# Row-maximum negation of the first head group moved into the last expert tiles, and the closing divide/merge/project sequence reordered

A Trainium2 kernel in raw Bass, reviewed for correctness before it was run.

## The reference

~~~python
import numpy as np
import jax
import jax.numpy as jnp
def _softmax(x, axis=-1):
    return jax.nn.softmax(x, axis=axis)
def _gelu(x):
    return jax.nn.gelu(x, approximate=True)
def _silu(x):
    return jax.nn.silu(x)
def _sigmoid(x):
    return jax.nn.sigmoid(x)
def _layernorm(x, axis=-1, eps=1e-05):
    m = jnp.mean(x, axis=axis, keepdims=True)
    v = jnp.var(x, axis=axis, keepdims=True)
    return (x - m) / jnp.sqrt(v + eps)
def _scatter_add(tgt, idx, src, axis=0):
    return tgt.at[idx].add(src)
def _segment_sum(src, seg, n):
    return jax.ops.segment_sum(src, seg, n)
kernel_name = 'mk_prb_d1_jaxref_r8_bf320b'
def setup_inputs(seed: int=0):
    np.random.seed(seed)
    _w = jnp.asarray
    def _L0_attn_setup():
        import jax, jax.numpy as jnp
        import numpy as np
        B, S, D, H = (2, 256, 256, 16)
        HD = D // H
        NEG = jnp.float32(-1000000000.0)
        key = jax.random.key(seed)
        ks = jax.random.split(key, 6)
        slopes = np.array([2 ** (-8.0 * (i + 1) / H) for i in range(H)], dtype=np.float32)
        return {'hidden_states': jax.random.normal(ks[0], (B, S, D), jnp.float32), 'qkv_w': jax.random.normal(ks[1], (3 * D, D), jnp.float32) * (1.0 / np.sqrt(D)), 'qkv_b': jax.random.normal(ks[2], (3 * D,), jnp.float32) * 0.01, 'out_w': jax.random.normal(ks[3], (D, D), jnp.float32) * (1.0 / np.sqrt(D)), 'out_b': jax.random.normal(ks[4], (D,), jnp.float32) * 0.01, 'alibi_slopes': jnp.asarray(slopes)}
    _L0_attn_in = _L0_attn_setup()
    def _L0_ffn_setup():
        import jax, jax.numpy as jnp
        import numpy as np
        B, S, H = (1, 128, 256)
        F = 128
        E = 16
        K = 2
        NS = 1
        ROUTE_SCALE = 1.0
        key = jax.random.key(seed)
        ks = jax.random.split(key, 8)
        def w(k, shape, fan_in):
            return jax.random.normal(k, shape, jnp.float32) * fan_in ** (-0.5)
        return {'hidden_states': jax.random.normal(ks[0], (B, S, H), jnp.float32), 'gate_w': w(ks[1], (H, E), H), 'expert_bias': jnp.zeros((E,), jnp.float32), 'shared_gate_w': w(ks[2], (H, F * NS), H), 'shared_up_w': w(ks[3], (H, F * NS), H), 'shared_down_w': w(ks[4], (F * NS, H), F * NS), 'experts_gate_up': w(ks[5], (E, H, 2 * F), H), 'experts_down': w(ks[6], (E, F, H), F)}
    _L0_ffn_in = _L0_ffn_setup()
    _d = {'L0_attn_hidden_states': _L0_attn_in['hidden_states'], 'L0_attn_qkv_w': _L0_attn_in['qkv_w'], 'L0_attn_qkv_b': _L0_attn_in['qkv_b'], 'L0_attn_out_w': _L0_attn_in['out_w'], 'L0_attn_out_b': _L0_attn_in['out_b'], 'L0_attn_alibi_slopes': _L0_attn_in['alibi_slopes'], 'L0_ffn_gate_w': _L0_ffn_in['gate_w'], 'L0_ffn_expert_bias': _L0_ffn_in['expert_bias'], 'L0_ffn_shared_gate_w': _L0_ffn_in['shared_gate_w'], 'L0_ffn_shared_up_w': _L0_ffn_in['shared_up_w'], 'L0_ffn_shared_down_w': _L0_ffn_in['shared_down_w'], 'L0_ffn_experts_gate_up': _L0_ffn_in['experts_gate_up'], 'L0_ffn_experts_down': _L0_ffn_in['experts_down']}
    _x0 = _d['L0_attn_hidden_states']
    _d['L0_attn_hidden_states'] = jax.random.normal(jax.random.fold_in(jax.random.key(seed), 1), (2, 1024, 256), dtype=_x0.dtype)
    del _x0
    return _d
def reference(L0_attn_hidden_states, L0_attn_qkv_w, L0_attn_qkv_b, L0_attn_out_w, L0_attn_out_b, L0_attn_alibi_slopes, L0_ffn_gate_w, L0_ffn_expert_bias, L0_ffn_shared_gate_w, L0_ffn_shared_up_w, L0_ffn_shared_down_w, L0_ffn_experts_gate_up, L0_ffn_experts_down):
    def _L0_attn_ref(hidden_states, qkv_w, qkv_b, out_w, out_b, alibi_slopes):
        import jax, jax.numpy as jnp
        import numpy as np
        B, S, D, H = (2, 256, 256, 16)
        HD = D // H
        NEG = jnp.float32(-1000000000.0)
        b, s, d = hidden_states.shape
        qkv = hidden_states @ qkv_w.T + qkv_b
        q, k, v = jnp.split(qkv, 3, axis=-1)
        q = q.reshape(b, s, H, HD)
        k = k.reshape(b, s, H, HD)
        v = v.reshape(b, s, H, HD)
        scale = 1.0 / np.sqrt(HD)
        scores = jnp.einsum('bqhd,bkhd->bhqk', q, k) * scale
        pos = jnp.arange(s)
        rel = (pos[None, :] - pos[:, None]).astype(jnp.float32)
        bias = alibi_slopes[:, None, None] * rel
        causal = pos[None, :] <= pos[:, None]
        scores = jnp.where(causal[None, None], scores + bias[None], NEG)
        attn = jax.nn.softmax(scores, axis=-1)
        out = jnp.einsum('bhqk,bkhd->bqhd', attn, v).reshape(b, s, d)
        out = out @ out_w.T + out_b
        return out
    def _L0_ffn_ref(hidden_states, gate_w, expert_bias, shared_gate_w, shared_up_w, shared_down_w, experts_gate_up, experts_down):
        import jax, jax.numpy as jnp
        import numpy as np
        B, S, H = (1, 128, 256)
        F = 128
        E = 16
        K = 2
        NS = 1
        ROUTE_SCALE = 1.0
        b, s, h = hidden_states.shape
        x = hidden_states.reshape(-1, h)
        T = x.shape[0]
        router_logits = (x @ gate_w).astype(jnp.float32)
        scores = jax.nn.sigmoid(router_logits)
        _, selected = jax.lax.top_k(scores + expert_bias[None, :], K)
        top_scores = jnp.take_along_axis(scores, selected, axis=1)
        top_scores = top_scores / (top_scores.sum(-1, keepdims=True) + 1e-20)
        top_scores = top_scores * ROUTE_SCALE
        shared = jax.nn.silu(x @ shared_gate_w) * (x @ shared_up_w) @ shared_down_w
        comb = jnp.zeros((T, E), jnp.float32).at[jnp.arange(T)[:, None], selected].add(top_scores)
        routed = jnp.zeros_like(x)
        for e in range(E):
            gu = x @ experts_gate_up[e]
            g, u = jnp.split(gu, 2, axis=-1)
            routed = routed + comb[:, e:e + 1] * (jax.nn.silu(g) * u @ experts_down[e])
        return (shared + routed).reshape(b, s, h)
    x = L0_attn_hidden_states
    xn = _layernorm(x, axis=-1)
    x = x + _L0_attn_ref(xn, L0_attn_qkv_w, L0_attn_qkv_b, L0_attn_out_w, L0_attn_out_b, L0_attn_alibi_slopes) + _L0_ffn_ref(xn, L0_ffn_gate_w, L0_ffn_expert_bias, L0_ffn_shared_gate_w, L0_ffn_shared_up_w, L0_ffn_shared_down_w, L0_ffn_experts_gate_up, L0_ffn_experts_down)
    return x
_drawn_inputs = setup_inputs
def setup_inputs(seed=0):
    import zlib
    import numpy as np
    out = dict(_drawn_inputs(seed))
    spreads = {'L0_ffn_expert_bias': (0.0, 0.1)}
    factors = {'L0_attn_qkv_b': 5.958, 'L0_attn_out_b': 7.617}
    for name, (base, spread) in spreads.items():
        noise = np.random.default_rng([zlib.crc32(name.encode()), seed]).standard_normal(out[name].shape)
        drawn = base * np.exp(spread * noise) if base else spread * noise
        out[name] = jnp.asarray(drawn.astype(out[name].dtype))
    for name, factor in factors.items():
        out[name] = (out[name] * factor).astype(out[name].dtype)
    return out
~~~

## The kernel before

This version passed the check below.

Parts that the change does not touch are left out, as marked.

~~~python
from contextlib import ExitStack
import numpy as np
import concourse.bass as bass
import concourse.mybir as mybir
F32 = mybir.dt.float32
F32R = mybir.dt.float32r
BF16 = mybir.dt.bfloat16
I32 = mybir.dt.int32
ALU = mybir.AluOpType
ACT = mybir.ActivationFunctionType
AX = mybir.AxisListType
P = 128
B, S, D, H = 2, 1024, 256, 16
HD = D // H
T = B * S
TT = T // P
KC = D // P
HG = 4
E, F, K_TOP = 16, 128, 2
NT = (K_TOP * T + E * (P - 1)) // P + 1
NT = -(-NT // (4 * HG)) * (4 * HG)
NTH = NT // HG
SLOTS = NT * P
NG = B * H // HG
QT = S // P
CH = 512
NEG = -1.0e30
LN_EPS = 1e-5
Q_PARTS = (0, 0, 0, 1, 1, 2)
K_PARTS = (0, 1, 2, 0, 1, 0)
AUX0 = 6 * HD
N_ALIBI = 12
N0 = AUX0 + N_ALIBI
K_MAX = N0
K_EXP = N0 + 3
N_AUX = K_EXP - AUX0
AUXP = H // 2 * N_AUX
STEPS = [(qc, kb) for qc in range(2) for kb in range(4 * qc + 4)]
NS = len(STEPS)
def max_pieces():
    out = [(0, 0, 4), (1, 0, 2), (1, 2, 2)]
    for qt in range(2, QT):
        out += [(qt, j, 1) for j in range(HG)]
    return out
PIECES = max_pieces()
NP = len(PIECES) + 1
NBUF = 4
RING = 6
EARLY = 3
def schedule():
    items = [("exp", s, j) for s in range(NS) for j in range(HG)]
    exp_cost = [CH - max(0, STEPS[s][1] * P - STEPS[s][0] * CH) + 230 for _, s, _ in items]
    pieces = []
    for (ahead, ps), (start, end) in WINDOWS:
        cost = [(1 + PIECES[p][0]) * P * PIECES[p][2] + 200 if p < NP - 1 else 100 for p in ps]
        pieces += [(start + (end - start) * sum(cost[:n]) / sum(cost), ahead, p) for n, p in enumerate(ps)]
    pieces.sort()
    out, now = [], 0
    for item, cost in zip(items, exp_cost):
        out.append(item)
        if item[2] == OUT_AFTER:
            out.append(("out", item[1]))
        now += cost / sum(exp_cost)
        while pieces and pieces[0][0] <= now:
            out.append(("max", *pieces.pop(0)[1:]))
    return out + [("max", *x[1:]) for x in pieces]
FIRST_HALF = 11
WINDOWS = [((1, range(EARLY, FIRST_HALF)), (0.0, 0.18)), ((1, range(FIRST_HALF, NP)), (0.2, 0.8)),
           ((2, range(EARLY)), (0.84, 0.98))]
OUT_AFTER = 3
ORDER = schedule()
FIRST_AT = [(q * NTH + NTH // 2) // QT for q in range(QT)]
FIRST_HEAD_AT = [NTH - QT + q for q in range(QT)]
FINAL = [("divide", (g, half)) for g in range(NG // 2) for half in range(2)]
for t, x in enumerate((g, half) for g in range(NG // 2, NG - 1) for half in range(2)):
    FINAL += [("project", t), ("divide", x)]
FINAL += [("last", 0), ("last", 1), ("project", QT - 2), ("project", QT - 1)]
BESIDE = len(FINAL)
FINAL += [("project", QT), ("last", 2), ("project", QT + 1), ("project", QT + 2), ("last", 3)]
FINAL += [("project", t) for t in range(QT + 3, 2 * QT)]
MERGED = [x for kind, x in FINAL if kind == "last" or kind == "divide" and x[0] % 2]
SUMS_AT = NG
def constants():
    bf = mybir.dt.np(BF16)
    k = np.arange(P)
    above = np.where(k[None, :] > k[:, None], NEG, 0.0)
    pos = np.arange(S)
    a, b, one = pos // 8 * 8, pos % 8, np.ones(S)
    tq = np.stack([one, a, one, b] * 3 + [one] * 3)
    tk = np.stack([a, one, b, one] * 3 + [one] * 3)
    coef = np.zeros((N_AUX, 2, 4), np.float32)
    for r in range(N_ALIBI):
        if r % 2 == 0:
            coef[r, 0, r // 4] = 1
            coef[r, 1, 3] = 1
        else:
            coef[r, 0, 3] = 1
            coef[r, 1, r // 4] = -1
    coef[N_ALIBI:, 1, 3] = 1
    e = np.arange(E)
    row = np.concatenate([E - e, (e[None, :] < e[:, None]).ravel(), np.tile(P * e, E), np.repeat(np.arange(NT), E)])
    sel = np.stack([(k[None, :] // 32 == np.arange(3 * HG)[:, None] % HG) & (k[None, :] % 32 // HD == par)
                    for par in range(2)], 1).astype(bf)
    perm = np.zeros((P, P), np.float32)
    perm[k, k // (P // 2) * (P // 2) + k % HD * HG + k // HD % HG] = 1
    lower = (k[:, None] < k[None, :]).astype(np.float32)
    return {
        "c_ident": np.eye(P, dtype=np.float32),
        "c_perm": perm,
        "c_bf": np.concatenate([np.eye(P), above, above.T, lower, np.ones((P, P))], 1).astype(bf),
        "c_pos": np.tile(np.concatenate([tq, tk], 1), (H // 2, 1)).astype(bf),
        "c_coef": np.tile(coef.reshape(N_AUX, 8), (H // 2, 1)),
        "c_sel": sel.reshape(3 * HG, 2 * P),
        "c_last": np.concatenate([(k[:, None] == k[None, :] // 32 * 32), (k[:, None] % 32 >= HD)], 1).astype(np.float32),
        "c_row": row.astype(np.float32),
    }
def build(nc, x, qkv_w, qkv_b, out_w, out_b, slopes, gate_w, ebias, sg_w, su_w, sd_w, e_gu, e_dn,
          c_ident, c_perm, c_bf, c_pos, c_coef, c_sel, c_last, c_row, y):
    ctx = ExitStack()
    with ctx:
        def sb(name, shape, dt=F32):
            return ctx.enter_context(nc.sbuf_tensor(name, shape, dt))
        def sem(name):
            return ctx.enter_context(nc.semaphore(name))
# ... lines 125 to 141 left out
        ps = ctx.enter_context(nc.psum_tensor("ps", [P, 8 * CH], F32))
        with nc.sbuf_tensor("xh", [P, KC, T], F32R) as xh, nc.sbuf_tensor("xl", [P, KC, T], F32R) as xl:
# ... lines 144 to 146 left out
        with ExitStack() as early:
            def tmp(name, shape, dt=F32):
                return early.enter_context(nc.sbuf_tensor(name, shape, dt))
            xn = tmp("xn", [P, TT, D])
            with ExitStack() as first:
                parts = first.enter_context(nc.sbuf_tensor("parts", [P, RING, 3, CH], BF16))
                part_r = first.enter_context(nc.sbuf_tensor("part_r", [P, 2, CH], F32))
# ... lines 154 to 192 left out
            with ExitStack() as first:
                te_h = first.enter_context(nc.sbuf_tensor("te_h", [P, 2, F], F32))
                hh = first.enter_context(nc.sbuf_tensor("hh", [P, 2, F], F32))
            with nc.sbuf_tensor("logits_t", [E, T], F32) as logits_t:
# ... lines 197 to 199 left out
            with ExitStack() as first:
                def now(name, shape, dt=F32):
                    return first.enter_context(nc.sbuf_tensor(name, shape, dt))
# ... lines 203 to 217 left out
        k_buf = [ks[:, 0], ks[:, 1], qk2[:, 1], qk3[:, 1]]
        def bank(n, w=CH, m=P):
            return ps[0:m, n * CH:n * CH + w]
        idb = cbf[:, 0:P]
        mask_q = cbf[:, P:2 * P]
        mask_k = cbf[:, 2 * P:3 * P]
        qkd = nc.dram_tensor("qk_parts", [2, 3, NG, HD, HG, S], BF16, kind="Internal").ap()
        auxd = nc.dram_tensor("aux_rows", [2, NG, HG, N_AUX, S], BF16, kind="Internal").ap()
        xsd = nc.dram_tensor("sorted_tokens", [SLOTS, D], F32, kind="Internal").ap()
        ysd = nc.dram_tensor("sorted_outputs", [SLOTS, D], F32, kind="Internal").ap()
# ... lines 228 to 310 left out
        JOBS = ([("w", kc, c) for kc in range(KC) for c in range(3)] + [("x", n, 0) for n in range(TT // 2)]
# ... lines 312 to 318 left out
        RANKS_AFTER = 6
        PLACE_AFTER = 2
        QKJ = [n for n, j in enumerate(JOBS) if j[0] == "qk"]
        NJ, NQK = len(JOBS), len(QKJ)
        HI_OF = [sum(j[0] in ("w", "x", "qk") for j in JOBS[:n + 1]) for n in range(NJ)]
        OUT_BANK = 3
        EXP_CREDIT, PV_CREDIT, MX_CREDIT = 3, 2, 2
        DMA = 16
        N_CONST = 11
        E_LATE = -(-(RING * 3 * CH * 2 + 2 * CH * 4) // (KC * 2 * F * 4))
        LOADS = 8
        SC = HD ** -0.5
        ROW_PIECES = [(side, t0, n) for side in range(2) for t0, n in ((0, 3), (3, 2), (5, 1), (AUX0, 0))]
        def load_piece(queue, g, piece):
# ... lines 333 to 344 left out
            else:
                src = qkd[1, 0:n, g:g + 1].rearrange("n g d j s -> (g d) n j s")
            queue.dma_start(dst[HD * t0:HD * (t0 + n), :, :], src).then_inc(done, DMA)
        @block.sync
        def _(sp):
# ... lines 350 to 353 left out
            for dst, src in ((cbf, c_bf), (pos_t, c_pos), (coef_t, c_coef), (sel, c_sel), (last_sel, c_last)):
                sp.dma_start(dst[:, :], src).then_inc(s_c, DMA)
            for half in range(2):
                heads = slopes[half * H // 2:(half + 1) * H // 2].rearrange("(h o) -> h o", o=1)
# ... lines 358 to 406 left out
                load_tile(k, k)
            sp.wait_ge(s_g1, 4)
            sp.wait_ge(s_free, NJ)
            def store_neg(g, par):
                sp.wait_ge(s_n, g + 1)
                for r in range(3):
                    sp.dma_start(q_buf[g % NBUF][N0 + r:N0 + r + 1, :, :].rearrange("o j (t c) -> o (j t) c", c=P),
                                 nr[:, par, r, :]).then_inc(s_nl[par], DMA)
            def next_tile(k, u):
                sp.wait_ge(s_hxt, k - 3)
                load_tile(k, u)
            for k in range(4, 7):
                next_tile(k, k % 4)
            for k in range(NT - 8):
                next_tile(k + 7, (k + 3) % 4)
                store_tile(k, k % 4)
                if k < (NBUF - 1) * LOADS:
                    load_piece(sp, 1 + k // LOADS, k % LOADS)
            next_tile(NT - 1, 3)
            for k in range(NT - 8, NT):
                store_tile(k, k % 4)
            store_neg(0, 0)
            for side in range(2):
                sp.dma_start(auxd[side, NG // 2:].rearrange("g j r s -> (g j r) s"),
                             auxd[side, 0:NG // 2].rearrange("g j r s -> (g j r) s")).then_inc(s_aux2, DMA)
            sp.wait_ge(s_aux2, 2 * DMA)
            for g in range(NG):
                if g + 1 < NG:
                    store_neg(g + 1, (g + 1) % 2)
                if g + NBUF < NG:
                    sp.wait_ge(s_st, (g + 1) * (HG * NS))
                    for piece in range(LOADS):
                        load_piece(sp, g + NBUF, piece)
            def rows_of_sums(g):
                for k in range(3):
                    sp.dma_start(inv[HG * k:HG * (k + 1), g, :].rearrange("j (c s) -> j c s", s=HG * S // P),
                                 sums_p[:, k, g, :]).then_inc(s_invd[g], DMA)
            sp.wait_ge(s_rec, 1)
            for g in range(NG - 2):
                rows_of_sums(g)
            sp.wait_ge(s_rec, 2)
            rows_of_sums(NG - 2)
            yv = y.rearrange("b (t p) d -> p (b t) d", p=P)
            for t in range(TT):
                sp.wait_ge(s_inv, FINAL.index(("project", t)) + 1)
                sp.dma_start(yv[:, t, :], x_sb[:, t, :]).then_inc(s_y, DMA)
            sp.wait_ge(s_y, DMA * TT)
        @block.gpsimd
        def _(pool):
# ... lines 456 to 471 left out
            link(g_.tensor_copy(sl[:, 0, :], slope_in[:, :]))
            link(g_.tensor_tensor(slr[:, 1, :], slope_in[:, :], sl[:, 0, :], ALU.subtract))
            link(g_.tensor_copy(sl[:, 1, :], slr[:, 1, :]))
            link(g_.tensor_tensor(slr[:, 2, :], slr[:, 1, :], sl[:, 1, :], ALU.subtract))
# ... lines 476 to 482 left out
            for n in range(4):
                side, half = n // 2, n % 2
                g_.tensor_scalar(aux[:, n, :], pos_t[:, side * S:(side + 1) * S], cq[:, side, half:half + 1], None,
                                ALU.mult).then_inc(s_aux, 1)
            pool.wait_ge(s_slot, 1)
            pool.wait_ge(s_clear, NT // 4 * DMA)
            for t in range(TT):
                for k in range(K_TOP):
                    g_.indirect_dma_start(out=xsd, out_offset=bass.IndirectOffsetOnAxis(ap=slot_i[:, k, t:t + 1], axis=0),
                                          in_=xn[:, t, :], in_offset=None).then_inc(s_scat, DMA)
            def copy_v(g, par):
                g_.tensor_copy(vg[:, par, :, :, HD * par:HD * (par + 1)],
# ... lines 495 to 510 left out
            for u in range(4):
                pool.wait_ge(s_ys[u], NT // 4 * DMA)
            def copy_next(g):
                pool.wait_ge(s_pv, PV_CREDIT + (g + 1) * NS)
# ... lines 515 to 550 left out
        def _(act):
            sc = nc.scalar
            act.dma_start(ident[:, :], c_ident).then_inc(s_id, DMA)
            act.dma_start(perm[:, :], c_perm).then_inc(s_id, DMA)
            act.dma_start(gw[:, :, :], gate_w.rearrange("(c p) e -> p c e", p=P)).then_inc(s_ws, DMA)
            act.dma_start(ws[:, :, 0, :], sg_w.rearrange("(c p) f -> p c f", p=P)).then_inc(s_ws, DMA)
            act.dma_start(ws[:, :, 1, :], su_w.rearrange("(c p) f -> p c f", p=P)).then_inc(s_ws, DMA)
            def high(n):
# ... lines 559 to 562 left out
                if kind == "w":
                    sc.activation(wh[:, a, b * D:(b + 1) * D], src[:, 0:D], ACT.Copy,
                                  scale=SC if b == 0 else 1.0).then_inc(s_hi, 1)
                elif kind == "x":
                    dst = xh[:, :, 2 * a * P:(2 * a + 2) * P].rearrange("p c (t n) -> p t c n", n=P)
                    sc.activation(dst, src.rearrange("p (t c n) -> p t c n", t=2, c=KC), ACT.Copy).then_inc(s_hi, 1)
                elif kind == "r":
                    sc.activation(prob[:, :, :], src[:, 0:TT * E].rearrange("p (t e) -> p t e", e=E), ACT.Exp,
                                  scale=-1.0).then_inc(s_prob, 1)
                elif kind == "qk":
# ... lines 573 to 575 left out
                    if i >= RING:
                        act.wait_ge(s_parts[i % RING], DMA * (i // RING))
                    sc.activation(parts[:, i % RING, 0, :], src, ACT.Identity, bias=qkb[:, a:a + 1]).then_inc(s_hi, 1)
                    if i:
                        middle(i - 1)
# ... lines 581 to 604 left out
            for c in range(4):
                act.wait_ge(s_g1, c + 1)
                if c >= 2:
                    act.wait_ge(s_h, c - 1)
                sc.activation(th[:, c % 2, :], bank(2 * c), ACT.Tanh, scale=0.5).then_inc(s_th, 1)
            def evacuate_tokens(k):
                act.wait_ge(s_hxt, k + 1)
                sc.activation(hx[:, (k + 1) % 2, 1:, :], bank((k + 1) % 2)[:, P:(1 + KC) * P].rearrange(
                    "p (c n) -> p c n", n=P), ACT.Copy).then_inc(s_hx, 1)
            def tile_tanh(k, v):
                act.wait_ge(s_gu, k + 1)
                sc.activation(te_h[:, v, :], bank(2 + v, F), ACT.Tanh, scale=0.5).then_inc(s_tt, 1)
            def tile_step(k, u, left):
                act.wait_ge(s_hxt, k + 4)
# ... lines 619 to 635 left out
            def exps(g, s, par):
                qc, kb = STEPS[s]
                lo = max(0, kb * P - qc * CH)
                for j in range(HG):
                    n = HG * s + j
                    act.wait_ge(s_st, g * (HG * NS) + n + 1)
                    if j == 0 and g * NS + s >= 4:
                        act.wait_ge(s_pv, PV_CREDIT + g * NS + s - 3)
                    sc.activation(pt[:, s % 4, j, lo:CH], bank(n % 3)[:, lo:CH], ACT.Exp).then_inc(s_exp, 1)
            def evacuate(g, qc):
                if g == 0 and qc == 0:
                    for stored in s_ys:
                        act.wait_ge(stored, NT // 4 * DMA)
                act.wait_ge(s_pv, PV_CREDIT + g * NS + (4 if qc == 0 else NS))
                sc.activation(ot[:, bass.ds(g, 1), qc * CH:(qc + 1) * CH].rearrange("p g s -> p (g s)"),
                              bank(OUT_BANK), ACT.Copy).then_inc(s_ev, 1)
            def pair(g):
                for s in range(2 * NS):
# ... lines 654 to 663 left out
        def _(dve):
            v = nc.vector
            v.memset(mx[:, :, :], 0.0).then_inc(s_mxf, MX_CREDIT)
            def statistics(q):
                dve.wait_ge(s_x[q], DMA)
# ... lines 669 to 673 left out
            def normalise(q):
# ... lines 675 to 677 left out
                if q >= 2:
                    v.scalar_tensor_tensor(shift[:, 4 * q:4 * q + 4], mv[:, 4 * q:4 * q + 4, 0], -1.0,
                                           rstd[:, 4 * q:4 * q + 4], ALU.mult, ALU.mult).then_inc(s_shift, 1)
                    return
                for t in range(4 * q, 4 * q + 4):
                    v.tensor_scalar(xn[:, t, :], x_sb[:, t, :], mv[:, t, 0:1], rstd[:, t:t + 1],
                                    ALU.subtract, ALU.mult).then_inc(s_xn, 1)
            def last_part(i):
                dve.wait_ge(s_mid, i + 1)
                v.tensor_tensor(parts[:, i % RING, 2, :], part_r[:, i % 2, :], parts[:, i % RING, 1, :],
                                ALU.subtract).then_inc(s_res, 1)
            def low(n):
                kind, a, b = JOBS[n]
                dve.wait_ge(s_job, n + 1)
                src = bank(n % 8)
                if kind == "w":
                    dve.wait_ge(s_hi, HI_OF[n])
                    v.scalar_tensor_tensor(wl[:, a, b * D:(b + 1) * D], src[:, 0:D], SC if b == 0 else 1.0,
                                           wh[:, a, b * D:(b + 1) * D], ALU.mult, ALU.subtract).then_inc(s_free, 1)
                elif kind == "o":
                    v.tensor_copy(wo_t[:, :, a * P:(a + 1) * P],
                                  src[:, 0:KC * P].rearrange("p (g n) -> p g n", n=P)).then_inc(s_free, 1)
                elif kind == "b":
                    v.tensor_scalar(qkb[:, 0:2], src[:, 0:2], SC, None, ALU.mult).then_inc(s_qkb, 1)
                    v.tensor_copy(qkb[:, 2:4], src[:, 2:4]).then_inc(s_qkb, 1)
                    dve.wait_ge(s_qkb, 2)
                    v.memset(token[:, 2:3], 0.0).then_inc(s_free, 1)
                elif kind == "x":
                    dve.wait_ge(s_hi, HI_OF[n])
                    cols = slice(2 * a * P, (2 * a + 2) * P)
                    v.tensor_tensor(xl[:, :, cols].rearrange("p c (t n) -> p t c n", n=P),
                                    src.rearrange("p (t c n) -> p t c n", t=2, c=KC),
                                    xh[:, :, cols].rearrange("p c (t n) -> p t c n", n=P),
                                    ALU.subtract).then_inc(s_free, 1)
                elif kind == "g":
                    v.tensor_copy(logits_t[:, a * CH:(a + 1) * CH], src[0:E, :]).then_inc(s_free, 1)
                elif kind == "r":
                    route()
                elif kind == "qk":
# ... lines 717 to 720 left out
                    v.scalar_tensor_tensor(part_r[:, i % 2, :], src, qkb[:, a:a + 1], parts[:, i % RING, 0, :],
                                           ALU.add, ALU.subtract).then_inc(s_free, 1)
                    if i:
                        last_part(i - 1)
# ... lines 725 to 759 left out
            def weights_of_choices():
# ... lines 761 to 765 left out
                for k in range(K_TOP):
                    v.tensor_tensor(gates[:, k, :], top[:, 2 + k, :], top[:, 5, :], ALU.mult).then_inc(s_gates, 1)
            def place():
                dve.wait_ge(s_rank, 1)
# ... lines 770 to 785 left out
            def experts_of_tiles():
                et = etab[:, :].rearrange("p (k e) -> p k e", e=E)
                then(v.tensor_tensor(et, cnt[:, 2, :].unsqueeze(1).broadcast_to([P, NT, E]), tile_no, ALU.is_le))
                then(v.reduce_sum(eid_f[:, :], et, axis=AX.X))
                v.tensor_scalar(eid[:, :], eid_f[:, :], float(E - 1), None, ALU.min).then_inc(s_eid, 1)
            for q in range(4):
                statistics(q)
# ... lines 793 to 798 left out
            dve.wait_ge(s_small_h, 2)
            v.tensor_tensor(gwl[:, :, :], gw[:, :, :], gwh[:, :, :], ALU.subtract).then_inc(s_small_l, 1)
            v.tensor_tensor(wsl[:, :, :, :], ws[:, :, :, :], wsh[:, :, :, :], ALU.subtract).then_inc(s_small_l, 1)
            for n in range(X0, G0):
                low(n)
# ... lines 804 to 808 left out
                    place()
            experts_of_tiles()
            def add_shared(n):
                dve.wait_ge(s_sh, n + 1)
                xs = x_sb[:, 2 * n:2 * n + 2, :].rearrange("p t d -> p (t d)")
                v.tensor_tensor(xs, xs, bank(n), ALU.add).then_inc(s_sha, 1)
            for c in range(4):
                dve.wait_ge(s_th, c + 1)
                v.scalar_tensor_tensor(th[:, c % 2, :], th[:, c % 2, :], 1.0, bank(2 * c), ALU.add, ALU.mult
                                       ).then_inc(s_ta, 1)
                dve.wait_ge(s_ta, c + 1)
                if c >= 2:
                    dve.wait_ge(s_sh, 2 * (c - 1))
                v.scalar_tensor_tensor(hsh[:, c % 2, :], th[:, c % 2, :], 0.5, bank(2 * c + 1), ALU.mult, ALU.mult
                                       ).then_inc(s_h, 1)
                if c >= 2:
                    for n in range(2 * (c - 2), 2 * (c - 1)):
                        add_shared(n)
            for n in range(TT // 4, TT // 2):
                add_shared(n)
            weights_of_choices()
            def tile_hidden(k, w):
                dve.wait_ge(s_tt, k + 1)
                v.scalar_tensor_tensor(te_h[:, w, :], te_h[:, w, :], 1.0, bank(2 + w, F), ALU.add, ALU.mult
                                       ).then_inc(s_tstep, 1)
                dve.wait_ge(s_tstep, k + 1)
                v.scalar_tensor_tensor(hh[:, w, :], te_h[:, w, :], 0.5, ps[:, (2 + w) * CH + F:(2 + w) * CH + 2 * F],
                                       ALU.mult, ALU.mult).then_inc(s_hh, 1)
            def tile_step(k, u, left, stored):
                dve.wait_ge(s_dn, k + 1)
                if stored is not None:
                    dve.wait_ge(s_ys[u], stored)
                v.tensor_copy(y_out[:, u, :], bank(4 + u % 2, D)).then_inc(s_yo, 1)
                if left > 2:
                    tile_hidden(k + 2, u % 2)
            def first_maxima(j, q, n):
                dve.wait_ge(s_fr, n + 1)
                v.reduce_max(mx[:, 0, :].rearrange("p (j t) -> p j t", j=HG)[:, bass.ds(j, 1), q],
                             ps[:, 6 * CH:6 * CH + (q + 1) * P], axis=AX.X).then_inc(s_ff, 1)
            def tile_steps(j, first, last):
                k = j * NTH
                for u in range(NTH):
                    stored = (j * (NTH // 4) + u // 4) * DMA
                    tile_step(k + u, u % 4, NTH - u if last else NT, None if first and u < 4 else stored)
                    for q in range(QT):
                        if (FIRST_HEAD_AT if first else FIRST_AT)[q] == u:
                            first_maxima(j, q, j * QT + q)
            for k in range(2):
                tile_hidden(k, k)
            tile_steps(0, True, False)
            with dve.Fori(1, HG - 1) as j:
                tile_steps(j, False, False)
            tile_steps(HG - 1, False, True)
            def maxima(g, par, p):
                n = (g - 1) * NP + p
                qt, j0, nj = PIECES[p]
                w = (qt + 1) * P
                dve.wait_ge(s_mxr, n + 1)
                src = ps[:, (4 + 2 * (p % 2)) * CH:(4 + 2 * (p % 2)) * CH + nj * w].rearrange("p (j w) -> p j w", j=nj)
                dst = mx[:, par, :].rearrange("p (j t) -> p j t", j=HG)[:, j0:j0 + nj, qt]
                last = v.reduce_max(dst, src, axis=AX.X)
                last.then_inc(s_mxf, 1)
            def negate(g, par, first=False):
                ready, freed, n = (s_fr, s_ff, HG * QT) if first else (s_mxr, s_mxf, g * NP - 1)
                dve.wait_ge(ready, n + 1)
                src = bank(6, P, HG * QT)
                v.tensor_scalar(nr[:, par, 0, :], src, -1.0, None, ALU.mult).then_inc(s_nstep, 1)
                dve.wait_ge(s_nstep, g * 2 + 1)
                v.scalar_tensor_tensor(nrf[:, par, :], src, -1.0, nr[:, par, 0, :], ALU.mult,
                                       ALU.subtract).then_inc(freed, 1)
                dve.wait_ge(freed, n + 1 if first else MX_CREDIT + n + 1)
                v.tensor_copy(nr[:, par, 1, :], nrf[:, par, :]).then_inc(s_nstep, 1)
                dve.wait_ge(s_nstep, g * 2 + 2)
                v.tensor_tensor(nr[:, par, 2, :], nrf[:, par, :], nr[:, par, 1, :], ALU.subtract).then_inc(s_n, 1)
            def beside(g, par, ahead):
                for dg, p in [x[1:] for x in ORDER if x[0] == "max"]:
                    if dg > ahead:
                        continue
                    q = (par + dg) % 2
                    if p == NP - 1:
                        negate(g + dg, q)
                    else:
                        maxima(g + dg, q, p)
            negate(0, 0, first=True)
            for p in range(EARLY):
                maxima(1, 1, p)
            for g in range(NG - 1):
                beside(g, g % 2, 2 if g < NG - 2 else 1)
            inverted = [0]
            def inverting(ins):
                ins.then_inc(s_invs, 1)
                inverted[0] += 1
                dve.wait_ge(s_invs, inverted[0])
            def invert(n, g0, g1):
                dve.wait_ge(s_sums[n], (g1 - g0 if n == 0 else 1) * DMA)
                whole, rest, part = sums[:, 1, g0:g1, :], sums[:, 2, g0:g1, :], sums_p[:, :, g0:g1, :]
                inverting(v.reciprocal(whole, sums[:, 0, g0:g1, :]))
                inverting(v.tensor_copy(part[:, 0], whole))
                inverting(v.tensor_tensor(rest, whole, part[:, 0], ALU.subtract))
                inverting(v.tensor_copy(part[:, 1], rest))
                v.tensor_tensor(part[:, 2], rest, part[:, 1], ALU.subtract).then_inc(s_rec, 1)
            invert(0, 0, NG - 2)
            dve.wait_ge(s_gad, K_TOP * TT)
            for m, (kind, n) in enumerate(FINAL):
                if m == SUMS_AT:
                    invert(1, NG - 2, NG - 1)
                dve.wait_ge(s_fin, m + 1)
                if kind == "divide":
                    g, half = n
                    o = ot[:, g, half * CH:(half + 1) * CH]
                    v.tensor_tensor(o, o, bank(4 + m % 4), ALU.mult).then_inc(s_inv, 1)
                    if g % 2:
                        both = ot[:, g - 1, half * CH:(half + 1) * CH]
                        dve.wait_ge(s_inv, m + 1)
                        v.tensor_tensor(both, both, o, ALU.add).then_inc(s_merged, 1)
                elif kind == "last":
                    o, both = (ot[:, g, n * 2 * P:(n + 1) * 2 * P] for g in (NG - 1, NG - 2))
                    total = bank(4 + m % 4, 2 * P)
                    v.reciprocal(total, total).then_inc(s_lastr, 1)
                    dve.wait_ge(s_lastr, n + 1)
                    v.scalar_tensor_tensor(o, o, last_sel[:, P:P + 1], total, ALU.mult, ALU.mult).then_inc(s_inv, 1)
                    dve.wait_ge(s_inv, m + 1)
                    v.tensor_tensor(both, both, o, ALU.add).then_inc(s_merged, 1)
                else:
                    v.tensor_tensor(x_sb[:, n, :], x_sb[:, n, :], bank(4 + m % 4, D), ALU.add).then_inc(s_inv, 1)
        @block.tensor
        def _(pe):
            te = nc.tensor
            def split_product(out, sides, first=True, last=True):
                ops = [(l, r) for (ah, al, bh, bl) in sides for l, r in ((al, bh), (ah, bl), (ah, bh))]
                for k, (l, r) in enumerate(ops):
# ... lines 940 to 1023 left out
            def tokens_in(k, u, v, need):
                pe.wait_ge(s_xin[u], need)
                for c in range(KC):
                    ins = te.transpose(ps[:, v * CH + (1 + c) * P:v * CH + (2 + c) * P],
                                       x_in[:, u, c * P:(c + 1) * P], ident[:, :])
                return ins
            def expert_of(k):
                return pe.value_load(eid[0:1, bass.ds(k, 1)], min_val=0, max_val=E - 1)
            def gate_up(k, w):
                e = expert_of(k)
                for c in range(KC):
                    ins = te.matmul(bank(2 + w, 2 * F), hx[:, 1 - w, 1 + c, :],
                                    w_gu[:, bass.ds(e, 1), c, :].rearrange("p o f -> p (o f)"),
                                    start=c == 0, stop=c == KC - 1)
                ins.then_inc(s_gu, 1)
            def tile_step(k, u, left, need):
                w = u % 2
                pe.wait_ge(s_hh, k + 1)
                ins = te.transpose(ps[:, w * CH:w * CH + P], hh[:, w, :], ident[:, :])
                if left > 3:
                    ins = tokens_in(k + 3, (u + 3) % 4, w, need)
# ... lines 1045 to 1047 left out
                e = expert_of(k)
                pe.wait_ge(s_hx, k + 4)
                te.matmul(bank(4 + w, D), hx[:, w, 0, :], w_dn[:, bass.ds(e, 1), :].rearrange("p o f -> p (o f)"),
                          start=True, stop=True).then_inc(s_dn, 1)
            def first_scores(j, q, n, first):
                if first and n == 0:
                    pe.wait_ge(s_first[0], LOADS * DMA)
                if not (first and n == 0):
                    pe.wait_ge(s_ff, n)
                w = (q + 1) * P
                qq = qs[0:K_MAX, 0, bass.ds(j, 1), q * P:(q + 1) * P].rearrange("p j s -> p (j s)")
                for c in range(0, w, CH):
                    e = min(w, c + CH)
                    te.matmul(ps[:, 6 * CH + c:6 * CH + e], qq,
                              ks[0:K_MAX, 0, bass.ds(j, 1), c:e].rearrange("p j s -> p (j s)"), start=True, stop=e < w)
                te.matmul(ps[:, 6 * CH + w - P:6 * CH + w], idb, mask_q, start=False, stop=True).then_inc(s_fr, 1)
            def tile_steps(j, first, last):
                k = j * NTH
                for u in range(NTH):
                    tile_step(k + u, u, NTH - u if last else NT, (j * (NTH // 4) + (u + 3) // 4 + 1) * DMA)
                    for q in range(QT):
                        if (FIRST_HEAD_AT if first else FIRST_AT)[q] == u:
                            first_scores(j, q, j * QT + q, first)
            pe.wait_ge(s_sha, 2)
            for k in range(2):
                tokens_in(k, k, (k + 1) % 2, DMA).then_inc(s_hxt, 1)
            pe.wait_ge(s_sha, 4)
            pe.wait_ge(s_eid, 1)
            pe.wait_ge(s_wgu, 2 * DMA)
            pe.wait_ge(s_wdn, DMA)
            for k in range(2):
                pe.wait_ge(s_hx, k + 1)
                gate_up(k, k)
            tokens_in(2, 2, 1, DMA).then_inc(s_hxt, 1)
            pe.wait_ge(s_hx, 3)
            tile_steps(0, True, False)
            with pe.Fori(1, HG - 1) as j:
                tile_steps(j, False, False)
            tile_steps(HG - 1, False, True)
            pe.wait_ge(s_ff, HG * QT)
            te.transpose(bank(6, P, HG * QT), mx[:, 0, :], ident[:, :]).then_inc(s_fr, 1)
            pe.wait_ge(s_yo, NT)
            pe.wait_ge(s_ff, HG * QT + 1)
            def max_scores(g, par, p):
                pe.wait_ge(s_mxf, (g - 1) * NP + p + 1)
                base = (4 + 2 * (p % 2)) * CH
                if p == NP - 1:
                    pe.wait_ge(s_mxf, MX_CREDIT + g * NP - 1)
                    te.transpose(bank(6, P, HG * QT), mx[:, par, :], ident[:, :]).then_inc(s_mxr, 1)
                    return
                qt, j0, nj = PIECES[p]
                w = (qt + 1) * P
                for j in range(j0, j0 + nj):
                    at = base + (j - j0) * w
                    q = q_buf[g % NBUF][0:K_MAX, j, qt * P:(qt + 1) * P]
                    for c in range(0, w, CH):
                        e = min(w, c + CH)
                        te.matmul(ps[:, at + c:at + e], q, k_buf[g % NBUF][0:K_MAX, j, c:e], start=True, stop=e < w)
                    ins = te.matmul(ps[:, at + w - P:at + w], idb, mask_q, start=False, stop=True)
                ins.then_inc(s_mxr, 1)
            def exp_scores(g, s, par, heads):
                qc, kb = STEPS[s]
                lo = max(0, kb * P - qc * CH)
                diag = kb * P >= qc * CH
                for j in heads:
                    n = HG * s + j
                    pe.wait_ge(s_exp, g * (HG * NS) + n + 1)
                    out = bank(n % 3)
                    ins = te.matmul(out[:, lo:CH], k_buf[g % NBUF][0:K_EXP, j, kb * P:(kb + 1) * P],
                                    q_buf[g % NBUF][0:K_EXP, j, qc * CH + lo:(qc + 1) * CH], start=True, stop=not diag)
                    if diag:
                        ins = te.matmul(out[:, lo:lo + P], idb, mask_k, start=False, stop=True)
                    ins.then_inc(s_st, 1)
            def weigh(g, s, par):
# ... lines 1122 to 1126 left out
                for j in range(HG):
                    ins = te.matmul(ps[32 * j:32 * j + 32, OUT_BANK * CH + lo:(OUT_BANK + 1) * CH], vg[:, par, kb, j, :],
                                    pt[:, s % 4, j, lo:CH], start=kb == 0, stop=kb == 4 * qc + 3,
                                    tile_position=(0, 32 * j))
                ins.then_inc(s_pv, 1)
            def final(m):
                kind, n = FINAL[m]
                if m == 0:
                    pe.wait_ge(s_mxf, MX_CREDIT + (NG - 1) * NP)
                if m >= 4:
                    pe.wait_ge(s_inv, m - 3)
# ... lines 1138 to 1152 left out
                ins.then_inc(s_fin, 1)
            def pair(g, last):
                beside = 0
                for par in range(2):
# ... lines 1157 to 1183 left out
NAMES = {
# ... lines 1185 to 1189 left out
def kernel(**inputs):
# ... lines 1191 to 1195 left out
    args = [nc.dram_tensor(k, a.shape, mybir.dt.from_np(a.dtype), kind="ExternalInput").ap()
            for k, a in arrays.items()]
    out = nc.dram_tensor("y", (B, S, D), F32, kind="ExternalOutput").ap()
# ... lines 1199 to 1201 left out
~~~

## The change

The change shortens two serial stretches. The last head's first-pass scores now run at one query tile per expert tile (`LAST_HEAD_AT`), so the transpose, the negation and the store of group 0's row maxima can run beside the remaining expert tiles at `FIRST_NEG_AT` instead of after them. In the closing list `FINAL`, the first two `last` items move forward among the batch-0 projections, and one projection moves behind `BESIDE`.

~~~diff
--- before.py
+++ after.py
@@ -70,15 +70,17 @@
 OUT_AFTER = 3
 ORDER = schedule()
 FIRST_AT = [(q * NTH + NTH // 2) // QT for q in range(QT)]
 FIRST_HEAD_AT = [NTH - QT + q for q in range(QT)]
+LAST_HEAD_AT = list(range(QT))
+FIRST_NEG_AT = QT + 1
 FINAL = [("divide", (g, half)) for g in range(NG // 2) for half in range(2)]
 for t, x in enumerate((g, half) for g in range(NG // 2, NG - 1) for half in range(2)):
-    FINAL += [("project", t), ("divide", x)]
-FINAL += [("last", 0), ("last", 1), ("project", QT - 2), ("project", QT - 1)]
+    FINAL += [("project", t), ("divide", x)] + [("last", t - 2)] * (t in (2, 3))
+FINAL += [("project", QT - 2)]
 BESIDE = len(FINAL)
-FINAL += [("project", QT), ("last", 2), ("project", QT + 1), ("project", QT + 2), ("last", 3)]
-FINAL += [("project", t) for t in range(QT + 3, 2 * QT)]
+FINAL += [("project", QT - 1), ("last", 2), ("project", QT), ("project", QT + 1), ("last", 3)]
+FINAL += [("project", t) for t in range(QT + 2, 2 * QT)]
 MERGED = [x for kind, x in FINAL if kind == "last" or kind == "divide" and x[0] % 2]
 SUMS_AT = NG
 def constants():
     bf = mybir.dt.np(BF16)
@@ -424,9 +426,10 @@
                     load_piece(sp, 1 + k // LOADS, k % LOADS)
             next_tile(NT - 1, 3)
             for k in range(NT - 8, NT):
                 store_tile(k, k % 4)
-            store_neg(0, 0)
+                if k == NT - NTH + FIRST_NEG_AT:
+                    store_neg(0, 0)
             for side in range(2):
                 sp.dma_start(auxd[side, NG // 2:].rearrange("g j r s -> (g j r) s"),
                              auxd[side, 0:NG // 2].rearrange("g j r s -> (g j r) s")).then_inc(s_aux2, DMA)
             sp.wait_ge(s_aux2, 2 * DMA)
@@ -826,8 +829,20 @@
                         add_shared(n)
             for n in range(TT // 4, TT // 2):
                 add_shared(n)
             weights_of_choices()
+            def negate(g, par, first=False):
+                ready, freed, n = (s_fr, s_ff, HG * QT) if first else (s_mxr, s_mxf, g * NP - 1)
+                dve.wait_ge(ready, n + 1)
+                src = bank(6, P, HG * QT)
+                v.tensor_scalar(nr[:, par, 0, :], src, -1.0, None, ALU.mult).then_inc(s_nstep, 1)
+                dve.wait_ge(s_nstep, g * 2 + 1)
+                v.scalar_tensor_tensor(nrf[:, par, :], src, -1.0, nr[:, par, 0, :], ALU.mult,
+                                       ALU.subtract).then_inc(freed, 1)
+                dve.wait_ge(freed, n + 1 if first else MX_CREDIT + n + 1)
+                v.tensor_copy(nr[:, par, 1, :], nrf[:, par, :]).then_inc(s_nstep, 1)
+                dve.wait_ge(s_nstep, g * 2 + 2)
+                v.tensor_tensor(nr[:, par, 2, :], nrf[:, par, :], nr[:, par, 1, :], ALU.subtract).then_inc(s_n, 1)
             def tile_hidden(k, w):
                 dve.wait_ge(s_tt, k + 1)
                 v.scalar_tensor_tensor(te_h[:, w, :], te_h[:, w, :], 1.0, bank(2 + w, F), ALU.add, ALU.mult
                                        ).then_inc(s_tstep, 1)
@@ -850,10 +865,12 @@
                 for u in range(NTH):
                     stored = (j * (NTH // 4) + u // 4) * DMA
                     tile_step(k + u, u % 4, NTH - u if last else NT, None if first and u < 4 else stored)
                     for q in range(QT):
-                        if (FIRST_HEAD_AT if first else FIRST_AT)[q] == u:
+                        if (FIRST_HEAD_AT if first else LAST_HEAD_AT if last else FIRST_AT)[q] == u:
                             first_maxima(j, q, j * QT + q)
+                    if last and u == FIRST_NEG_AT:
+                        negate(0, 0, first=True)
             for k in range(2):
                 tile_hidden(k, k)
             tile_steps(0, True, False)
             with dve.Fori(1, HG - 1) as j:
@@ -867,20 +884,8 @@
                 src = ps[:, (4 + 2 * (p % 2)) * CH:(4 + 2 * (p % 2)) * CH + nj * w].rearrange("p (j w) -> p j w", j=nj)
                 dst = mx[:, par, :].rearrange("p (j t) -> p j t", j=HG)[:, j0:j0 + nj, qt]
                 last = v.reduce_max(dst, src, axis=AX.X)
                 last.then_inc(s_mxf, 1)
-            def negate(g, par, first=False):
-                ready, freed, n = (s_fr, s_ff, HG * QT) if first else (s_mxr, s_mxf, g * NP - 1)
-                dve.wait_ge(ready, n + 1)
-                src = bank(6, P, HG * QT)
-                v.tensor_scalar(nr[:, par, 0, :], src, -1.0, None, ALU.mult).then_inc(s_nstep, 1)
-                dve.wait_ge(s_nstep, g * 2 + 1)
-                v.scalar_tensor_tensor(nrf[:, par, :], src, -1.0, nr[:, par, 0, :], ALU.mult,
-                                       ALU.subtract).then_inc(freed, 1)
-                dve.wait_ge(freed, n + 1 if first else MX_CREDIT + n + 1)
-                v.tensor_copy(nr[:, par, 1, :], nrf[:, par, :]).then_inc(s_nstep, 1)
-                dve.wait_ge(s_nstep, g * 2 + 2)
-                v.tensor_tensor(nr[:, par, 2, :], nrf[:, par, :], nr[:, par, 1, :], ALU.subtract).then_inc(s_n, 1)
             def beside(g, par, ahead):
                 for dg, p in [x[1:] for x in ORDER if x[0] == "max"]:
                     if dg > ahead:
                         continue
@@ -888,9 +893,8 @@
                     if p == NP - 1:
                         negate(g + dg, q)
                     else:
                         maxima(g + dg, q, p)
-            negate(0, 0, first=True)
             for p in range(EARLY):
                 maxima(1, 1, p)
             for g in range(NG - 1):
                 beside(g, g % 2, 2 if g < NG - 2 else 1)
@@ -1065,10 +1069,13 @@
                 k = j * NTH
                 for u in range(NTH):
                     tile_step(k + u, u, NTH - u if last else NT, (j * (NTH // 4) + (u + 3) // 4 + 1) * DMA)
                     for q in range(QT):
-                        if (FIRST_HEAD_AT if first else FIRST_AT)[q] == u:
+                        if (FIRST_HEAD_AT if first else LAST_HEAD_AT if last else FIRST_AT)[q] == u:
                             first_scores(j, q, j * QT + q, first)
+                    if last and u == FIRST_NEG_AT:
+                        pe.wait_ge(s_ff, HG * QT)
+                        te.transpose(bank(6, P, HG * QT), mx[:, 0, :], ident[:, :]).then_inc(s_fr, 1)
             pe.wait_ge(s_sha, 2)
             for k in range(2):
                 tokens_in(k, k, (k + 1) % 2, DMA).then_inc(s_hxt, 1)
             pe.wait_ge(s_sha, 4)
@@ -1083,10 +1090,8 @@
             tile_steps(0, True, False)
             with pe.Fori(1, HG - 1) as j:
                 tile_steps(j, False, False)
             tile_steps(HG - 1, False, True)
-            pe.wait_ge(s_ff, HG * QT)
-            te.transpose(bank(6, P, HG * QT), mx[:, 0, :], ident[:, :]).then_inc(s_fr, 1)
             pe.wait_ge(s_yo, NT)
             pe.wait_ge(s_ff, HG * QT + 1)
             def max_scores(g, par, p):
                 pe.wait_ge(s_mxf, (g - 1) * NP + p + 1)
~~~

## The check

The check is the build for the chip, then a run in the instruction-level simulator with its race detector on. The run must end, and the outputs must be finite and agree with the reference within bounds. The ways it can end:

A. it passes
B. a data race: two accesses to the same memory (SBUF, PSUM or DRAM) that nothing orders, a PSUM bank conflict among them
C. a semaphore race: a wait that different increments can meet, or an increment or clear that is not ordered with a wait and can change what the wait sees
D. deadlock or hang: instructions wait on each other for ever, whether the build finds the cycle, the simulator stops, or the run times out
E. NaN or inf turns up in an output or on the way
F. wrong values: finite, but they differ from the reference by more than the check allows
G. a read of memory that was never written or still holds another tile's data, or an access out of bounds
H. the build refuses the kernel: no space, an operand or instruction that the hardware rules do not allow, or a check of the builder such as low-precision accumulation
I. the chip stops the program with an error

## The review, before the run

**Early negation**

- Constants: NT = 48, NTH = 12, QT = 8, `LAST_HEAD_AT` = 0..7, `FIRST_NEG_AT` = 9.
- `s_ff` and `s_fr`: four heads of eight maxima make 32 on each. At u = 9 PE waits `s_ff` 32, then its transpose makes `s_fr` 33. `negate` waits 33 and its second instruction makes `s_ff` 33. PE waits for that before `max_scores` takes bank 6 again. Safe.
- PSUM: tiles 46 and 47 use banks 0 to 5, while the transpose and negation use bank 6. Safe.
- Deadlock: DVE waits for a transpose that follows PE's tile 45. That tile needs `tile_hidden(45)`, which DVE issued in step 43. SP reaches `store_neg(0, 0)` at k = 45, inside range(40, 48). Tile 47's load is already queued. Tile 46 needs 11 stores of its buffer, the last of them tile 42's. No cycle.
- `store_neg` writes rows 108..110 of `q_buf[0]`, while `first_scores` reads rows 0..107. Safe.
- `s_nstep`, `s_n` and `s_nl` keep their order.
- The allocation of `nr` and `nrf` is not shown. If they shared space with expert buffers, running earlier would race. This is a smaller doubt.

**The new FINAL**

There are still 34 items and BESIDE is 23. The order from m = 12 is:
- 12 project 2, 13 divide (5,0), 14 last 0
- 15 project 3, 16 divide (5,1), 17 last 1
- 18 project 4, 19 divide (6,0)
- 20 project 5, 21 divide (6,1), 22 project 6

Projections still ascend. SP recomputes its waits with `FINAL.index`. `s_lastr` still sees last 0..3 in order. Project 8 at m = 25 waits `s_inv` 22, which covers both group 6 divides.

**The place that deserves the least trust: `ot[:, 6, 0:512]`**

`last` normalises group 7 and then does `v.tensor_tensor(both, both, o, ALU.add).then_inc(s_merged, 1)`, where `both` is group NG-2 = 6. Before the change, both halves of group 6 were divided first, and `dve.wait_ge(s_inv, m + 1)` covered those writes. Now last 0 and last 1 add into columns 0..511 before divide (6,0) does `v.tensor_tensor(o, o, bank(4 + m % 4), ALU.mult)` on the same columns.

*Ordering.* The add at m = 17 writes columns 256..511 and increments only `s_merged`. The multiply at m = 19 reads and writes them.
- DVE's waits in between are `s_fin` 19 and 20.
- PE's item 19 waits `s_inv` 16, from `pe.wait_ge(s_inv, m - 3)`.
- Project 4 belongs to batch 0. It needs only the (3,1) merge, so its hidden wait is most likely `s_merged` 4, while last 1's add is the eighth.

So nothing shown orders the add's completion before the multiply's read. Program order on VectorE is not enough: the Trainium skill's VectorE page says its drain does not make a same-engine read-after-write safe. The kernel respects this elsewhere, with a self-wait before each dependent DVE step in `negate`, `invert` and `last`. Last 0's add is at least followed by a DVE wait on later `s_inv` counts.

*Values.* The result is wrong even if the order holds. `c_sel` is zero where `k % 32 // HD != par`, so divide (6,0) multiplies the odd 16-row halves by zero. Those rows already hold group 7's finished heads. Four heads of batch 1 vanish for its first 512 queries. At the first tokens this is roughly 0.5 in the output, so the comparison would fail too.

The race detector should report during the run, before outputs are compared. F comes first only if the detector accepts same-engine order or a hidden wait on `s_merged` closes the gap.

**Other points**

- PE's `last` needs the group 7, qc = 0 evacuation and now sits at 14 and 17 of 23. If items are spread over the 12 steps, that is about step 7, after the fourth step's weighting. A hang is unlikely.
- No new shapes, dtypes or instructions appear.

Chances: A 3%, B 56%, C 2%, D 4%, E 1%, F 32%, G 1%, H 1%, I 0%.

Forecast: B

## The result

The version failed with a data race.

~~~text
RaceCondition: Single-core race (core 0)
READ(ot) without proper synchronization with prior op WRITE(ot) which is DVE instruction #601, but this READ is only synchronized with DVE instructions through #600.
Prior Instruction I-3421 : DVE TensorTensor wait:S[final_bank_freed]>=18 out=[dt.float32@ot_set+6400:[[8192, 128], [1, 256]]] in=[dt.float32@ot_set+6400:[[8192, 128], [1, 256]], dt.float32@ot_set+7424:[[8192, 128], [1, 256]]] op=AluOpType.add  update:S[outputs_of_two_groups_merged]++1
Current Instruction I-3425 : DVE TensorTensor wait:S[final_step_ready]>=20 out=[dt.float32@ot_set+6144:[[8192, 128], [1, 512]]] in=[dt.float32@ot_set+6144:[[8192, 128], [1, 512]], dt.float32@ps_set+3584:[[4096, 128], [1, 512]]] op=AluOpType.mult  update:S[final_bank_freed]++1
~~~

## The repair

A later version passed the same check. Against the failing version:

~~~diff
--- before.py
+++ after.py
@@ -68,26 +68,26 @@
 WINDOWS = [((1, range(EARLY, FIRST_HALF)), (0.0, 0.18)), ((1, range(FIRST_HALF, NP)), (0.2, 0.8)),
            ((2, range(EARLY)), (0.84, 0.98))]
 OUT_AFTER = 3
 ORDER = schedule()
 FIRST_AT = [(q * NTH + NTH // 2) // QT for q in range(QT)]
 FIRST_HEAD_AT = [NTH - QT + q for q in range(QT)]
 LAST_HEAD_AT = list(range(QT))
 FIRST_NEG_AT = QT + 1
 FINAL = [("divide", (g, half)) for g in range(NG // 2) for half in range(2)]
-for t, x in enumerate((g, half) for g in range(NG // 2, NG - 1) for half in range(2)):
-    FINAL += [("project", t), ("divide", x)] + [("last", t - 2)] * (t in (2, 3))
+for t, x in enumerate(((4, 0), (4, 1), (5, 0), (6, 0), (5, 1), (6, 1))):
+    FINAL += [("project", t), ("divide", x)] + [("last", t - 3)] * (t in (3, 4))
 FINAL += [("project", QT - 2)]
 BESIDE = len(FINAL)
 FINAL += [("project", QT - 1), ("last", 2), ("project", QT), ("project", QT + 1), ("last", 3)]
 FINAL += [("project", t) for t in range(QT + 2, 2 * QT)]
 MERGED = [x for kind, x in FINAL if kind == "last" or kind == "divide" and x[0] % 2]
-SUMS_AT = NG
+SUMS_AT = NG - 2
 def constants():
     bf = mybir.dt.np(BF16)
     k = np.arange(P)
     above = np.where(k[None, :] > k[:, None], NEG, 0.0)
     pos = np.arange(S)
     a, b, one = pos // 8 * 8, pos % 8, np.ones(S)
     tq = np.stack([one, a, one, b] * 3 + [one] * 3)
     tk = np.stack([a, one, b, one] * 3 + [one] * 3)
     coef = np.zeros((N_AUX, 2, 4), np.float32)
~~~

## Which parts matter

Each of these was run through the same check:

- only the part of the repair at lines 77 to 78 (from `for t, x in enumerate((g, half) for g in range(NG // 2, NG - 1) for ha`) of the failing version: passed the check
- only the part of the repair at lines 84 to 84 (from `SUMS_AT = NG`) of the failing version: failed with a data race, as before

## Why

**The fault.** It is in how `FINAL` is built:

`FINAL += [("project", t), ("divide", x)] + [("last", t - 2)] * (t in (2, 3))`

The first eight items (m = 0 to 7) divide groups 0 to 3. Among the items that follow are:
- m = 13 divide (5,0), 14 last 0
- m = 16 divide (5,1), 17 last 1
- m = 18 project 4
- m = 19 divide (6,0)

A `last` item normalises group 7 and adds it into group 6: `v.tensor_tensor(both, both, o, ALU.add).then_inc(s_merged, 1)`. Last 0 and last 1 therefore update `ot[:, 6, 0:256]` and `ot[:, 6, 256:512]`. Divide (6,0) then runs `v.tensor_tensor(o, o, bank(4 + m % 4), ALU.mult)` on `ot[:, 6, 0:512]`, after both adds. In the version before, (6,0) was m = 17 and last 0 was m = 20.

**How the message arises.** `ot` has 8 × 1024 floats per partition.
- The prior instruction writes offset 6400 = 6·1024 + 256, length 256. It reads 7424 = 7·1024 + 256 and waits for 18. This is last 1's add at m = 17; its semaphore `final_bank_freed` matches `s_inv`.
- The current instruction reads and writes 6144 = 6·1024, length 512. It reads PSUM offset 3584, which is bank 7 = 4 + 19 % 4, and waits for 20. This is divide (6,0) at m = 19.

The add increments only `s_merged`. In the code shown, nothing on the divide's path waits for that increment:
- The newest `s_inv` count that DVE has waited for is 18. It is raised by the multiply issued just before the add, which fits "only synchronized with DVE instructions through #600" against #601.
- The divide's `s_fin` wait comes from PE, which waited `s_inv` 16 for item 19.

Last 0's add is older than #600, so it is covered.

**The arithmetic is wrong too.** Group 6 must be normalised before group 7 is added. With the order reversed, group 6's factor is applied to group 7's finished rows. `c_sel` is zero where `k % 32 // HD` differs from `par`, so those rows would be multiplied by zero. PE's lines that fill the bank are not shown, and no run shown reached the output comparison with this order.

**The repair.** The new tuple `((4, 0), (4, 1), (5, 0), (6, 0), (5, 1), (6, 1))`, with `t - 3` at t = 3 and 4, puts divide (6,0) at m = 15, last 0 at 16 and last 1 at 19. The adds' own `dve.wait_ge(s_inv, m + 1)` then waits for 17 and 20. That covers the divide's increment, the sixteenth.

This is a cure and not a silencing: group 6 is normalised first, and the wait already in `last` orders the add behind it. Alone, this part passed the check, output comparison included.

`SUMS_AT = NG - 2` only inverts group 6's sums two items sooner, presumably to suit the earlier divide. Alone, it failed with a data race, as before. The early negation (`LAST_HEAD_AT`, `FIRST_NEG_AT`, the moved `negate`) is unchanged in the passing version and has no part in the fault.

A bare wait on the eighth `s_merged` before divide (6,0) should quiet the report but leave the wrong order of arithmetic (not run).

**Not settled.** The failing run stopped at the race, so the size of any output error is unknown.

## On a chip

Yes, most likely through wrong values whatever the timing: the code normalises group 6 after group 7 has been added to it, and `c_sel` indicates that group 7's rows would be zeroed. The race alone may be harmless, since project 4's DVE op stands between the two accesses and the VectorE page says one intervening DVE op removed the stale reads it measured. No chip run is shown.

## The review in hindsight

The forecast was right, and it named the very pair that the tool printed: the add at m = 17 against the multiply at m = 19 on `ot[:, 6, 0:512]`.

The deciding step was to write out `FINAL` with its indices and ask, for group 6, which of its writers now came first. The next step was to set the only increment of last 1's add, `s_merged`, against the waits that remained: `s_fin` 19 and 20 on DVE, and `s_inv` 16 on PE. The remark that last 0's add is covered by later `s_inv` waits also agrees with "through #600".

The review saw the fault in the values as well, and ranked the race first because the detector reports before outputs are compared.

One small flaw lies in the appeal to the VectorE page. The page does say that the drain does not make a same-engine read-after-write safe, but it adds that one intervening DVE op removed the staleness measured. Project 4 is such an op here. That does not change the detector's verdict, yet it weakens the race as a danger on silicon and leaves the order of the arithmetic as the stronger argument.

## What to carry to other kernels

When a list of steps is reordered, take each buffer updated in place and check that its normalise, merge and read steps still come in the same relative order; here the merge moved ahead of the normalise. Then recheck which semaphore each moved write raises: a self-wait that covered the old predecessor need not cover the new one, and program order on VectorE does not count as synchronisation for the race detector. Prefer restoring the order to adding a wait, since a wait cannot put right a product taken after the sum.
